# A change to a kernel

A Trainium2 kernel in raw Bass. Each change is traced through the code before it is run; then its result is given, and at the end why.

## The inputs

From the reference program:

~~~python
kernel_name = 'mk_early_fusion_embed_d2_tok_img1024_r4_21337b'
~~~

The reference program's inputs, by name, type and shape:

~~~text
x: float32 [16, 3, 256, 256]
x_txt: int32 [16, 128]
L0_tok_scharr: float32 [2, 1, 3, 3]
L0_txt_U: float32 [25000, 64]
L0_txt_s: float32 [64]
L0_txt_Vt: float32 [64, 256]
L0_attn_Wq: float32 [256, 256]
L0_attn_bq: float32 [256]
L0_attn_Wk: float32 [256, 256]
L0_attn_bk: float32 [256]
L0_attn_Wv: float32 [256, 256]
L0_attn_bv: float32 [256]
L0_attn_Wo: float32 [256, 256]
L0_attn_bo: float32 [256]
L0_ffn_w_router: float32 [256]
L0_ffn_w_block: float32 [256, 256]
L1_attn_a_params: float32 [128]
L1_attn_B_w: float32 [256, 256]
L1_attn_C_w: float32 [256, 256]
L1_attn_D: float32 [256]
L1_ffn_shared_w1: float32 [1024, 256]
L1_ffn_shared_b1: float32 [1024]
L1_ffn_shared_w2: float32 [256, 1024]
L1_ffn_shared_b2: float32 [256]
L1_ffn_router_w: float32 [8, 256]
L1_ffn_router_b: float32 [8]
L1_ffn_spec_w1: float32 [8, 1024, 256]
L1_ffn_spec_b1: float32 [8, 1024]
L1_ffn_spec_w2: float32 [8, 256, 1024]
L1_ffn_spec_b2: float32 [8, 256]
~~~

## The kernel

This version passes the check below. Parts that the changes do not touch are left out, as marked.

~~~python
from contextlib import ExitStack
import numpy as np
import concourse.bass as bass
from concourse import mybir
F32 = mybir.dt.float32
F32R = mybir.dt.float32r
BF16 = mybir.dt.bfloat16
I32 = mybir.dt.int32
U32 = mybir.dt.uint32
ALU = mybir.AluOpType
ACT = mybir.ActivationFunctionType
AX_X = mybir.AxisListType.X
P = 128
NB = 16
IMG = 256
D = 256
KB = D // P
NT = 3
T = NT * P
R = 64
NH, DK = 16, 16
# ... lines 22 to 25 left out
F = 1024
FB = F // P
# ... lines 28 to 34 left out
HG = 2
NU = NT * NH // HG
PAIRS = P // (HG * DK)
UPT = NH // HG
PB = 4
# ... lines 40 to 48 stand in the diff
CHAIN_STEPS = 17
# ... lines 50 to 52 left out
        self.sem, self.per, self.start, self.steps = sem, per, start, 0
    def at(self, b, n):
        return b * self.per + (n + self.start)
def build(nc, t):
    with ExitStack() as ctx:
# ... lines 58 to 60 left out
        def signal(name, per):
            signals.append(Signal(ctx.enter_context(nc.semaphore(name)), per, 1))
            return signals[-1]
        def dma_signal(name, per):
            return Signal(ctx.enter_context(nc.semaphore(name)), per, 0)
        ps = ctx.enter_context(nc.psum_tensor("ps", [P, 8, 512], F32))
        ident = sb("ident", [P, P])
        ident_bf = sb("ident_bf", [P, P], BF16)
        mask_bf = sb("mask_bf", [P, 2, 2 * P], BF16)
        ones9 = sb("ones9", [P, P])
        tap = sb("tap", [P, 18])
        tap_edge = sb("tap_edge", [3, 2, 3])
        band = sb("band", [P, 2, 3, P])
        band_edge = sb("band_edge", [3, 2, 2, P])
        wq = sb("wq", [P, KB, D])
        wk = sb("wk", [P, KB, D])
# ... lines 77 to 82 left out
        vt = sb("vt", [R, D])
        s_col = sb("s_col", [R, 1])
# ... lines 85 to 93 left out
        before = sb("before", [P, NT, T], BF16)
        after = sb("after", [P, NT, T], BF16)
# ... lines 96 to 124 left out
        gates = sb("gates", [P, 3, NT])
# ... lines 126 to 130 left out
        gray = room("gray", [P, 2, IMG + 2])
        halo = room("halo", [3, 2, IMG])
        edges = room("edges", [P, 2, 2 * IMG])
        ub = room("ub", [P, P])
        usT = room("usT", [R, P])
# ... lines 136 to 138 left out
        xn = room("xn", [P, NT, D])
        xT = room("xT", [P, KB, T])
        q_full = xn[:].rearrange("p i d -> p (i d)").rearrange("p (k t) -> p k t", k=KB)
        q_hi = room("q_hi", [P, KB, T], F32R)
        q_lo = room("q_lo", [P, KB, T], F32R)
        k_hi = room("k_hi", [P, KB, T], F32R)
# ... lines 145 to 147 left out
        vaug = room("vaug", [P, NT, NH, VW])
        sumv = room("sumv", [P, D])
        mx = room("mx", [P, 2, HG])
        prob = room("prob", [P, PB, HG, 2 * P])
        pT = room("pT", [P, 2, HG, 2, P])
        rden = room("rden", [P, NH])
        ctx_t = room("ctx_t", [P, 4, P])
# ... lines 155 to 210 left out
        slot_dram = nc.dram_tensor("slot_rows", (P * NE * TILES, 2), I32, kind="Internal").ap()
# ... lines 212 to 222 left out
        gray_ready = signal("gray_ready", 1)
        halo_loaded = dma_signal("halo_loaded", 96)
        conv_done = signal("conv_done", 2)
        abs_done = signal("abs_done", 2)
        h_ready = signal("h_ready", 1)
        ub_ready = signal("ub_ready", 1)
# ... lines 229 to 234 stand in the diff
        proj_done = signal("proj_done", 3)
        q_ready = signal("q_ready", 1)
        k_ready = signal("k_ready", 1)
        parts_ready = signal("parts_ready", 1)
        stacked = [dma_signal(f"stacked{g}", 16 * 3 * (1 + HG)) for g in range(PAIRS)]
        v_ready = signal("v_ready", 1)
        sumv_done = signal("sumv_done", 1)
        sumv_ready = signal("sumv_ready", 1)
        hbo_ready = signal("hbo_ready", 1)
        head_step = signal("head_step", 3)
        head_stats_ready = signal("head_stats_ready", 1)
# ... lines 246 to 252 stand in the diff
        pv_done = signal("pv_done", NU)
        ctx_ready = signal("ctx_ready", NT)
        ctx_turned = signal("ctx_turned", NT)
        pv_read = signal("pv_read", NT)
        cx_ready = signal("cx_ready", NT)
        cx_turned = signal("cx_turned", NT)
# ... lines 259 to 265 stand in the diff
        block_done = signal("block_done", 2)
        block_ready = signal("block_ready", 2)
        u_done = signal("u_done", 1)
        u_read = signal("u_read", 1)
# ... lines 270 to 286 left out
        hid_ready = signal("hid_ready", FB)
# ... lines 288 to 291 left out
        slots_cleared = dma_signal("slots_cleared", 0)
        diff_ready = signal("diff_ready", 1)
        ratio_ready = signal("ratio_ready", 1)
# ... lines 295 to 351 left out
        def _(sp):
# ... lines 353 to 370 left out
            def store_h4(b):
                sp.wait_ge(h4_ready.sem, h4_ready.at(b, 1))
                rows = t["out"][0:NB * T].rearrange("(b i p) d -> b p i d", b=NB, i=NT)
                sp.dma_start(rows[bass.ds(b, 1)].rearrange("o p i d -> p (o i) d"), h4[:]).then_inc(h4_stored.sem, 16)
                sp.wait_ge(h4_stored.sem, h4_stored.at(b, 16))
                sp.sem_inc(h4_sent.sem, 1)
            def stack(b):
                def put(g, n, q, k):
                    if q is not None:
                        sp.dma_start(qs[2 * DK * n:2 * DK * (n + 1), g].bitcast(F32),
                                     q[2 * DK * g:2 * DK * (g + 1)].bitcast(F32)).then_inc(stacked[g].sem, 16)
                    for j in range(HG if k is not None else 0):
                        r = DK * (HG * g + j)
                        sp.dma_start(ks[DK * (HG * n + j):DK * (HG * n + j + 1), g, :, j].bitcast(F32),
                                     k[r:r + DK].bitcast(F32)).then_inc(stacked[g].sem, 16)
                sp.wait_ge(q_ready.sem, q_ready.at(b, 1))
                sp.wait_ge(zeros_ready.sem, zeros_ready.at(0, 1))
# ... lines 388 to 408 stand in the diff
            sp.dma_start(slot_dram.rearrange("(p n) k -> p n k", p=P), t["no_slot"]).then_inc(slots_cleared.sem, 16)
            sp.dma_start(flat[:], t["no_slot"][:, 0:FLAT]).then_inc(slots_cleared.sem, 16)
            sp.wait_ge(zeros_ready.sem, zeros_ready.at(0, 1))
# ... lines 412 to 422 stand in the diff
            sp.dma_start(table[:], slot_dram.rearrange("(p n) k -> p n k", p=P)).then_inc(route_loaded.sem, 16)
            def load_weights(e):
                for dst, src in ((w1_raw, t["w1"]), (w2_raw, t["w2"])):
                    sp.dma_start(dst[:], src[bass.ds(e, 1)].rearrange("o p k n -> (o p) k n")
# ... lines 427 to 451 left out
        def _(pool):
# ... lines 453 to 462 left out
            def link(ins, steps, b):
                steps.steps += 1
                ins.then_inc(steps.sem, 1)
                pool.wait_ge(steps.sem, steps.at(b, steps.steps))
            def residual(b):
                pool.wait_ge(h_ready.sem, h_ready.at(b, 1))
                pool.wait_ge(h1_ready.sem, h1_ready.at(b, 0))
                for i in range(NT):
                    ins = pool.tensor_tensor(hbo[:, i], h[:, i], bo_row[:], ALU.add)
                ins.then_inc(hbo_ready.sem, 1)
# ... lines 473 to 492 left out
            def head_deviations(b):
                head_pool_step.steps = 0
                deviations(ln, head_stats_ready, head_rstd_ready, head_pool_step, b, 0)
# ... lines 496 to 515 left out
            def dispatch(b):
                pool.wait_ge(slot_ready.sem, slot_ready.at(b, 1))
                pool.sem_inc(pool_go.sem, 1)
                for k in range(2):
                    for i in range(NT):
                        n = k * NT + i
                        pool.indirect_dma_start(slot_dram, bass.IndirectOffsetOnAxis(row_i[:, n:n + 1], axis=0),
# ... lines 523 to 551 stand in the diff
                pool.tensor_tensor(w2_lo[half][:], w2_raw[:], w2_hi[half][:], ALU.subtract).then_inc(w_split.sem, 1)
# ... lines 553 to 589 left out
        def _(act):
            act.wait_ge(loaded.sem, loaded.at(0, NLOAD))
            act.wait_ge(u_gathered.sem, u_gathered.at(0, 16 * NB))
            act.wait_ge(set_up.sem, set_up.at(0, NSET))
# ... lines 594 to 608 stand in the diff
                for dst in (q_hi, q_full):
                    for m in range(KB):
# ... lines 611 to 616 stand in the diff
                    act.wait_ge(turned.sem, turned.at(b, u + 1))
                    act.wait_ge(pv_done.sem, pv_done.at(b, max(u - 1, 0)))
                    act.activation(pT[:, u % 2, :, k0:2, :],
                                   ps[:, 2 + u % 2, :].rearrange("p (h k q) -> p h k q", h=2, k=2)[:, :, k0:2, :],
# ... lines 621 to 634 stand in the diff
                    act.wait_ge(wo_done.sem, wo_done.at(b, i))
                    act.activation(cxT[:], ps[:, 5, 0:D].rearrange("p (k q) -> p k q", k=KB), ACT.Copy
                                   ).then_inc(cxT_ready.sem, 1)
            def turned_rows(b, n):
# ... lines 639 to 645 left out
                act.activation(xcT[:], ps[:, 6:8, 0:T], ACT.Copy).then_inc(xcT_ready.sem, 1)
            def block_outputs(b, n):
                act.wait_ge(block_done.sem, block_done.at(b, n + 1))
                if n == 0:
                    act.activation(srow[:], ps[:, 7, 0:T], ACT.Copy).then_inc(block_ready.sem, 1)
                else:
                    act.activation(g[:].rearrange("p i d -> p (i d)"),
                                   ps[:, 6:8, :].rearrange("p a c -> p (a c)")[:, 0:NT * D], ACT.Gelu_apprx_tanh
                                   ).then_inc(block_ready.sem, 1)
            def hidden_layer(b, f):
                if f == 0:
                    act.wait_ge(down_done.sem, down_done.at(b, 0))
# ... lines 658 to 665 stand in the diff
                        if s in (BLOCK + 1, BLOCK + 2):
# ... lines 667 to 703 stand in the diff
            act.wait_ge(bounds_ready.sem, bounds_ready.at(0, 1))
            def hidden(q, half, e):
                lo, hi = expert_bounds(act, e)
                with act.Fori(lo, hi) as j:
                    act.wait_ge(b_loaded[half].sem, b_loaded[half].at(q, 32))
                    act.wait_ge(edown_done.sem, edown_done.at(j, 0))
                    for f in range(FB):
                        act.wait_ge(eup_done.sem, eup_done.at(j, f + 1))
                        act.activation(hid_hi[:, f], ps[:, f % 4, 0:CHUNK], ACT.Gelu_apprx_tanh,
                                       bias=b1[half][:, f:f + 1])
                        act.wait_ge(elo_ready.sem, elo_ready.at(j, max(f - 3, 0)))
                        act.activation(hid_full[:, f % 4], ps[:, f % 4, 0:CHUNK], ACT.Gelu_apprx_tanh,
                                       bias=b1[half][:, f:f + 1]).then_inc(ehid_ready.sem, 1)
# ... lines 717 to 720 left out
        def _(dve):
            def link(ins, steps, b):
                steps.steps += 1
                ins.then_inc(steps.sem, 1)
                dve.wait_ge(steps.sem, steps.at(b, steps.steps))
# ... lines 726 to 807 left out
            def make_gray(b):
                head_step.steps = 0
                dve.wait_ge(x_loaded.sem, x_loaded.at(b, 32))
                dve.wait_ge(conv_done.sem, conv_done.at(b, 0))
# ... lines 812 to 814 left out
                dve.scalar_tensor_tensor(out=gray[:, :, 1:IMG + 1], in0=xin[:, :, 2], scalar=GRAY[2], in1=xin[:, :, 0],
                                         op0=ALU.mult, op1=ALU.add).then_inc(gray_ready.sem, 1)
# ... lines 817 to 829 stand in the diff
                dve.wait_ge(xT_turned.sem, xT_turned.at(b, 0))
# ... lines 831 to 837 stand in the diff
                    ins = dve.tensor_scalar(k_hi[:, m], ps[:, 2 + m, 0:T], bk[:, m:m + 1], None, ALU.add)
                ins.then_inc(k_ready.sem, 1)
                dve.wait_ge(k_ready.sem, k_ready.at(b, 1))
                for m in range(KB):
                    dve.scalar_tensor_tensor(out=k_lo[:, m], in0=ps[:, 2 + m, 0:T], scalar=bk[:, m:m + 1],
# ... lines 843 to 868 stand in the diff
                    dve.wait_ge(ctx_turned.sem, ctx_turned.at(b, i + 1))
                    link(dve.reciprocal(rden[:], pv[:, :, DK]), att_step, b)
                    dve.wait_ge(cx_turned.sem, cx_turned.at(b, i))
                    dve.tensor_tensor(cx[:].rearrange("p (h d) -> p h d", h=NH), pv[:, :, 0:DK],
                                      rden[:].unsqueeze(2).to_broadcast([P, NH, DK]),
                                      ALU.mult).then_inc(pv_read.sem, 1)
                    dve.wait_ge(pv_read.sem, pv_read.at(b, i + 1))
                    dve.wait_ge(sumv_ready.sem, sumv_ready.at(b, 1))
                    dve.tensor_tensor(cx[:], cx[:], sumv[:], ALU.add).then_inc(cx_ready.sem, 1)
# ... lines 878 to 884 left out
            def chain_scale(b, n):
                dve.wait_ge(xc_turned.sem, xc_turned.at(b, n))
                dve.wait_ge(rstd_ready.sem, rstd_ready.at(b, n + 1))
                normalise(hc, xc, lnc).then_inc(xc_ready.sem, 1)
# ... lines 889 to 987 left out
            def shared_sum(b):
                dve.wait_ge(h4_sent.sem, h4_sent.at(b, 0))
                dve.wait_ge(hb2_ready.sem, hb2_ready.at(b, 1))
                dve.wait_ge(down_done.sem, down_done.at(b, 1))
                dve.tensor_tensor(h4[:].rearrange("p i d -> p (i d)"), hb2[:].rearrange("p i d -> p (i d)"),
                                  ps[:, 6:8, :].rearrange("p a c -> p (a c)")[:, 0:NT * D], ALU.add
                                  ).then_inc(h4_ready.sem, 1)
            def slot_rows(b):
# ... lines 996 to 1011 left out
                dve.tensor_tensor(pay[:, 1, :, 1].bitcast(F32), gates[:, 1], pay[:, 0, :, 1].bitcast(F32), ALU.mult)
                link(dve.scalar_tensor_tensor(out=row_f[:], in0=rank_i[:, 1], scalar=float(NE * TILES), in1=rank_i[:, 2],
                                              op0=ALU.mult, op1=ALU.add), slot_step, b)
                dve.tensor_copy(pay[:, :, :, 0], tok[:].unsqueeze(1).to_broadcast([P, 2, NT]))
                link(dve.scalar_tensor_tensor(out=row_i[:], in0=pick[:].rearrange("p k i -> p (k i)"),
# ... lines 1017 to 1064 stand in the diff
            dve.wait_ge(totals_done.sem, totals_done.at(0, 1))
            link(dve.tensor_copy(total[:], ps[:, 0, 0:NE]), route_step, 0)
            link(dve.tensor_tensor(over[:], total[:].unsqueeze(2).to_broadcast([P, NE, RAMP]),
                                   ramp[:].unsqueeze(1).to_broadcast([P, NE, RAMP]), ALU.is_gt), route_step, 0)
            link(dve.tensor_reduce(chunks[:, 0], over[:], AX_X, ALU.add), route_step, 0)
# ... lines 1070 to 1124 left out
        def _(pe):
# ... lines 1126 to 1131 left out
                              start=(j == 0), stop=(j == KB - 1))
# ... lines 1133 to 1183 stand in the diff
                if s < NU:
                    i, g = s // UPT, s % UPT
                    c0 = 0 if i else P
                    keys = slice((i - 1) * P + c0, (i + 1) * P)
# ... lines 1188 to 1194 stand in the diff
                              ).then_inc(scores_done.sem, 1)
                if TURN <= s < NU + TURN:
                    u = s - TURN
                    pe.wait_ge(exp_done.sem, exp_done.at(b, u + 1))
                    pe.wait_ge(pT_ready.sem, pT_ready.at(b, max(u - 1, 0)))
# ... lines 1200 to 1203 left out
                    ins.then_inc(turned.sem, 1)
# ... lines 1205 to 1231 left out
                if s >= UPT + PV + 4 and (s - UPT - PV - 4) % UPT == 0:
                    i = (s - UPT - PV - 4) // UPT
                    pe.wait_ge(cxT_ready.sem, cxT_ready.at(b, i + 1))
                    for k in range(KB):
                        ins = pe.matmul(ps[:, 5, D:2 * D], cxT[:, k], wo[:, k], start=(k == 0), stop=(k == KB - 1))
# ... lines 1237 to 1247 stand in the diff
                ins.then_inc(xc_turned.sem, 1)
# ... lines 1249 to 1253 left out
            def up(b, f):
                if f == 1:
                    pe.wait_ge(logit_read.sem, logit_read.at(b, 1))
                pe.wait_ge(hid_ready.sem, hid_ready.at(b, max(f - 1, 0)))
                for k in range(KB):
# ... lines 1259 to 1276 stand in the diff
                for i in range(1, NT):
                    pe.matmul(ps[:, 5, i * NE:w], ones_bf[:], flat_hot[:, 0:w - i * NE], start=False, stop=False)
# ... lines 1279 to 1287 stand in the diff
                        pe.matmul(ps[:, 7, 0:T], wr_bc[:, k], xcT[:, k], start=(k == 0), stop=(k == KB - 1))
                    block_tile(0)
                    block_tile(1).then_inc(block_done.sem, 1)
                if s == BLOCK + 2:
                    pe.wait_ge(block_ready.sem, block_ready.at(b, 1))
                    block_tile(2).then_inc(block_done.sem, 1)
                if s == TURN1 + 2:
                    pe.wait_ge(xcT_ready.sem, xcT_ready.at(b, 2))
                    for m in range(2):
                        for k in range(KB):
# ... lines 1298 to 1362 stand in the diff
# ... lines 1363 to 1442 left out
    scale = np.where(r == 0, 1.0, 2.0) / D
# ... lines 1444 to 1460 left out
~~~

## The check

Each version is built for the chip and then run in the instruction-level simulator with its race detector on. The run must end, and the outputs must be finite and agree with the reference within bounds. A version can fail by a data race, a semaphore race, a deadlock, NaN or inf, wrong values, a read of memory that it has not written, or a refusal by the build. The simulator fills memory that was never written with NaN and refuses most reads of bytes that still belong to an earlier tile. The race detector takes semaphore waits and drains, with what follows from them, as order. Queue order serves between TensorE's matmuls and transposes, except in the row-tile case below; on another engine it does not order a compute instruction's write after an earlier compute instruction's read, whatever the distance. It also counts as data races, when nothing orders them, two engines on one PSUM bank and 32-partition quadrant, reads included; two matmuls from different row tiles of one tiling mode into one bank and quadrant; and two Pool instructions in which different Q7 cores both read or both write the same 16 partitions, the cores being counted from each operand's start partition. A wait on an engine's compute instruction covers its earlier compute instructions. Most reads of SBUF or PSUM bytes last written under another tensor's name are refused, padding included.

## Change 1, to the kernel above

~~~diff
--- before.py
+++ after.py
@@ -40,9 +40,10 @@
 TURN, PV = 2, 3
 SLOTS = NU + PV + 6
 VW = 2 * DK
-TURN0, BLOCK, RANK = 1, 3, 5
-TURN1, STATE, OUT = 14, 16, 20
-TURN2, GRAY_AT, CONV, UP = 24, 19, 25, 27
+RANKS, TURN0, BLOCK, RANK = 0, 2, 4, 6
+DOWN, TEXT, GRAY_AT, TURN1 = 8, 8, 13, 15
+STATE, CONV, OUT = 17, 18, 22
+ROWS, TURN2, UP = 22, 26, 28
 NEWTON = 3
 GUESS = 0x5F3759DF - 2 ** 30 - 2 ** 22
 LN_STEPS = 1 + 4 * NEWTON
@@ -229,6 +230,7 @@
         uT_ready = signal("uT_ready", 1)
         usT_ready = signal("usT_ready", 1)
         text_done = signal("text_done", 1)
+        text_read = signal("text_read", 1)
         xn_ready = signal("xn_ready", 1)
         xT_turned = signal("xT_turned", 1)
         xT_ready = signal("xT_ready", 1)
@@ -246,7 +248,7 @@
         head_rstd_ready = signal("head_rstd_ready", 1)
         head_pool_step = signal("head_pool_step", LN_STEPS)
         scores_done = signal("scores_done", NU)
-        sub_done = signal("sub_done", NU)
+        max_done = signal("max_done", NU)
         exp_done = signal("exp_done", NU)
         turned = signal("probs_turned", NU)
         pT_ready = signal("pT_ready", NU)
@@ -259,7 +261,7 @@
         cxT_ready = signal("cxT_ready", NT)
         wo_done = signal("wo_done", NT)
         h1_ready = signal("h1_ready", NT)
-        att_step = signal("attention_step", NU + NT)
+        att_step = signal("attention_step", NT)
         xc_ready = signal("xc_ready", 3)
         xc_turned = signal("xc_turned", 3)
         xcT_ready = signal("xcT_ready", 3)
@@ -388,21 +390,25 @@
                 for g in range(PAIRS):
                     put(g, 0, q_hi, None)
                     put(g, 2, q_hi, None)
+                sp.wait_ge(k_ready.sem, k_ready.at(b, 1))
+                for g in range(PAIRS):
+                    put(g, 0, None, k_hi)
+                    put(g, 1, None, k_hi)
                 sp.wait_ge(parts_ready.sem, parts_ready.at(b, 1))
                 for g in range(PAIRS):
-                    put(g, 0, None, k_hi)
-                    put(g, 1, q_lo, k_hi)
+                    put(g, 1, q_lo, None)
                     put(g, 2, None, k_lo)
-            def sequence(b, chain, head):
+            def sequence(b, late, chain, head):
                 if head:
                     load_image(b + 1)
+                if late:
+                    store_h4(b - 2)
+                if head:
                     load_halo(b + 1)
                 if chain:
                     store_rows(b - 1)
                 if head:
                     stack(b + 1)
-                if chain:
-                    store_h4(b - 1)
             load_image(0)
             for dst, src in late_loads:
                 sp.dma_start(dst[:], src).then_inc(late_loaded.sem, 16)
@@ -412,11 +418,13 @@
             sp.dma_start(xn_dram[NB * T:].rearrange("(k p) d -> p k d", p=P), h4[:, 0:2]).then_inc(slots_cleared.sem, 16)
             load_halo(0)
             stack(0)
-            sequence(0, False, True)
-            with sp.Fori(1, NB - 1) as b:
-                sequence(b, True, True)
-            sequence(NB - 1, True, False)
-            sequence(NB, True, False)
+            sequence(0, False, False, True)
+            sequence(1, False, True, True)
+            with sp.Fori(2, NB - 1) as b:
+                sequence(b, True, True, True)
+            sequence(NB - 1, True, True, False)
+            sequence(NB, True, True, False)
+            sequence(NB + 1, True, False, False)
             sp.wait_ge(h4_sent.sem, h4_sent.at(NB, 0))
             sp.dma_start(ramp[:], t["ramp"].partition_broadcast(P)).then_inc(route_loaded.sem, 16)
             sp.wait_ge(pay_free.sem, pay_free.at(NB, 0))
@@ -523,29 +531,33 @@
                                                 pay[:, k, i], None).then_inc(slot_stored.sem, 16)
                 pool.wait_ge(slot_stored.sem, slot_stored.at(b, slot_stored.per))
                 pool.sem_inc(pay_free.sem, 1)
-            def sequence(b, att, chain, head):
+            def sequence(b, att, late, chain, head):
+                if late:
+                    dispatch(b - 2)
                 if chain:
                     chain_deviations(b - 1, 1)
                     direct_term(b - 1)
                     states(b - 1)
+                if head:
+                    head_deviations(b + 1)
+                if chain:
                     chain_deviations(b - 1, 2)
                     shared_residual(b - 1)
-                if head:
-                    head_deviations(b + 1)
-                    residual(b + 1)
                 if att:
                     chain_deviations(b, 0)
-                if chain:
-                    dispatch(b - 1)
+                if head:
+                    residual(b + 1)
             head_deviations(0)
             residual(0)
-            sequence(0, True, False, True)
+            pool.wait_ge(slots_cleared.sem, slots_cleared.at(0, 48))
+            sequence(0, True, False, False, True)
             pool.wait_ge(late_loaded.sem, late_loaded.at(0, NLATE))
-            pool.wait_ge(slots_cleared.sem, slots_cleared.at(0, 48))
-            with pool.Fori(1, NB - 1) as b:
-                sequence(b, True, True, True)
-            sequence(NB - 1, True, True, False)
-            sequence(NB, False, True, False)
+            sequence(1, True, False, True, True)
+            with pool.Fori(2, NB - 1) as b:
+                sequence(b, True, True, True, True)
+            sequence(NB - 1, True, True, True, False)
+            sequence(NB, False, True, True, False)
+            sequence(NB + 1, False, True, False, False)
             def split_weights(half, e, off):
                 pool.wait_ge(hi_ready.sem, hi_ready.at(e, off + 1))
                 pool.tensor_tensor(w1_lo[half][:], w1_raw[:], w1_hi[half][:], ALU.subtract)
@@ -594,15 +606,18 @@
             def text_rows(b):
                 act.wait_ge(uT_ready.sem, uT_ready.at(b, 0))
                 act.activation(ub[:, 0:R], u_all[:, bass.ds(b, 1), :], ACT.Copy).then_inc(ub_ready.sem, 1)
+            def magnitude(b, i):
+                if i == 0:
+                    act.wait_ge(h_ready.sem, h_ready.at(b, 0))
+                act.wait_ge(conv_done.sem, conv_done.at(b, i + 1))
+                act.activation(edges[:, i], ps[:, 6 + i], ACT.Abs, scale=0.5).then_inc(abs_done.sem, 1)
             def magnitudes(b):
-                act.wait_ge(h_ready.sem, h_ready.at(b, 0))
                 for i in range(2):
-                    act.wait_ge(conv_done.sem, conv_done.at(b, i + 1))
-                    act.activation(edges[:, i], ps[:, i], ACT.Abs, scale=0.5).then_inc(abs_done.sem, 1)
+                    magnitude(b, i)
             def projections(b):
                 act.wait_ge(xT_turned.sem, xT_turned.at(b, 1))
                 act.wait_ge(proj_done.sem, proj_done.at(b, 0))
-                act.activation(xT[:], ps[:, 2:4, 0:T], ACT.Copy).then_inc(xT_ready.sem, 1)
+                act.activation(xT[:], ps[:, 6:8, 0:T], ACT.Copy).then_inc(xT_ready.sem, 1)
             def queries(b):
                 act.wait_ge(proj_done.sem, proj_done.at(b, 1))
                 act.wait_ge(scores_done.sem, scores_done.at(b, 0))
@@ -611,6 +626,12 @@
                         ins = act.activation(dst[:, m], ps[:, m, 0:T], ACT.Identity, bias=bq[:, m:m + 1], scale=SCALE)
                 ins.then_inc(q_ready.sem, 1)
             def unit(b, s):
+                if s >= UPT + PV and (s - UPT - PV) % UPT == 0:
+                    i = (s - UPT - PV) // UPT
+                    act.wait_ge(pv_done.sem, pv_done.at(b, UPT * (i + 1)))
+                    act.wait_ge(ctx_turned.sem, ctx_turned.at(b, i))
+                    act.activation(ctx_t[:].rearrange("p g q -> p (g q)"), ps[:, 4], ACT.Copy
+                                   ).then_inc(ctx_ready.sem, 1)
                 if TURN <= s < NU + TURN:
                     u = s - TURN
                     k0 = 0 if u >= UPT else 1
@@ -621,14 +642,13 @@
                                    ACT.Copy).then_inc(pT_ready.sem, 1)
                 if s < NU:
                     w = slice(0 if s >= UPT else P, 2 * P)
-                    act.wait_ge(sub_done.sem, sub_done.at(b, s + 1))
-                    act.activation(prob[:, s % PB, :, w], prob[:, s % PB, :, w], ACT.Exp).then_inc(exp_done.sem, 1)
-                if s >= UPT + PV and (s - UPT - PV) % UPT == 0:
-                    i = (s - UPT - PV) // UPT
-                    act.wait_ge(pv_done.sem, pv_done.at(b, UPT * (i + 1)))
-                    act.wait_ge(ctx_turned.sem, ctx_turned.at(b, i))
-                    act.activation(ctx_t[:].rearrange("p g q -> p (g q)"), ps[:, 4], ACT.Copy
-                                   ).then_inc(ctx_ready.sem, 1)
+                    act.wait_ge(max_done.sem, max_done.at(b, s + 1))
+                    act.wait_ge(turned.sem, turned.at(b, max(s - PB + 1, 0)))
+                    for hh in range(HG):
+                        ins = act.activation(prob[:, s % PB, hh, w],
+                                             ps[:, s % 2, hh * 2 * P + w.start:(hh + 1) * 2 * P], ACT.Exp,
+                                             bias=mx[:, s % 2, hh:hh + 1])
+                    ins.then_inc(exp_done.sem, 1)
                 if s >= UPT + PV + 3 and (s - UPT - PV - 3) % UPT == 0:
                     i = (s - UPT - PV - 3) // UPT
                     act.wait_ge(cx_turned.sem, cx_turned.at(b, i + 1))
@@ -658,8 +678,15 @@
                 act.wait_ge(up_done.sem, up_done.at(b, f + 1))
                 act.activation(hid[:, f], ps[:, 6 + f % 2, 0:T], ACT.Gelu_apprx_tanh, bias=sb1[:, f:f + 1]
                                ).then_inc(hid_ready.sem, 1)
-            def sequence(b, att, chain, head):
+            def gate_ratio(b):
+                act.wait_ge(diff_ready.sem, diff_ready.at(b, 1))
+                act.activation(gates[:, 1], gates[:, 0], ACT.Exp).then_inc(ratio_ready.sem, 1)
+            def sequence(b, att, late, chain, head):
                 for s in range(SLOTS):
+                    if head and s in (CONV + 2, CONV + 4):
+                        magnitude(b + 1, (s - CONV) // 2 - 1)
+                    if head and s == ROWS + 3:
+                        projections(b + 1)
                     if chain:
                         if s in (TURN0, TURN1, TURN2):
                             turned_rows(b - 1, (TURN0, TURN1, TURN2).index(s))
@@ -667,37 +694,29 @@
                             block_outputs(b - 1, s - BLOCK - 1)
                     if att:
                         unit(b, s)
-                    if chain:
-                        if UP <= s < UP + FB:
-                            hidden_layer(b - 1, s - UP)
-                    if head and s == CONV - 1:
+                    if late and s == RANKS:
+                        gate_ratio(b - 2)
+                    if head and s == TEXT - 1:
                         text_rows(b + 1)
-                    if head and s == CONV:
-                        magnitudes(b + 1)
-                rest = range(SLOTS - UP, FB) if chain else ()
-                for f in rest[:1]:
-                    hidden_layer(b - 1, f)
-                if head:
-                    projections(b + 1)
-                for f in rest[1:2]:
-                    hidden_layer(b - 1, f)
-                if head:
-                    queries(b + 1)
-                for f in rest[2:]:
-                    hidden_layer(b - 1, f)
+                    if head and s == TURN2:
+                        queries(b + 1)
+                    if chain and UP <= s < UP + FB:
+                        hidden_layer(b - 1, s - UP)
                 if chain:
-                    act.wait_ge(diff_ready.sem, diff_ready.at(b - 1, 1))
-                    act.activation(gates[:, 1], gates[:, 0], ACT.Exp).then_inc(ratio_ready.sem, 1)
+                    for f in range(SLOTS - UP, FB):
+                        hidden_layer(b - 1, f)
             text_rows(0)
             magnitudes(0)
             projections(0)
             queries(0)
-            sequence(0, True, False, True)
+            sequence(0, True, False, False, True)
             act.wait_ge(late_loaded.sem, late_loaded.at(0, NLATE))
-            with act.Fori(1, NB - 1) as b:
-                sequence(b, True, True, True)
-            sequence(NB - 1, True, True, False)
-            sequence(NB, False, True, False)
+            sequence(1, True, False, True, True)
+            with act.Fori(2, NB - 1) as b:
+                sequence(b, True, True, True, True)
+            sequence(NB - 1, True, True, True, False)
+            sequence(NB, False, True, True, False)
+            gate_ratio(NB - 1)
             act.wait_ge(w_loaded.sem, w_loaded.at(0, 32))
             act.activation(w1_hi[0][:], w1_raw[:], ACT.Copy)
             act.activation(w2_hi[0][:], w2_raw[:], ACT.Copy).then_inc(hi_ready.sem, 1)
@@ -817,13 +836,15 @@
             def make_text(b):
                 dve.wait_ge(uT_ready.sem, uT_ready.at(b, 1))
                 dve.wait_ge(text_done.sem, text_done.at(b, 0))
-                dve.tensor_scalar(usT[:], ps[0:R, 2, 0:P], s_col[:], None, ALU.mult).then_inc(usT_ready.sem, 1)
+                dve.tensor_scalar(usT[:], ps[0:R, 7, D:D + P], s_col[:], None, ALU.mult).then_inc(usT_ready.sem, 1)
+            def text_in(b):
+                dve.wait_ge(hbo_ready.sem, hbo_ready.at(b, 0))
+                dve.wait_ge(text_done.sem, text_done.at(b, 1))
+                dve.tensor_copy(h[:, 2], ps[:, 7, D:2 * D]).then_inc(text_read.sem, 1)
             def make_rows(b):
                 dve.wait_ge(abs_done.sem, abs_done.at(b, 2))
-                dve.wait_ge(hbo_ready.sem, hbo_ready.at(b, 0))
-                dve.tensor_tensor(h[:, 0:2], edges[:, :, 0:IMG], edges[:, :, IMG:2 * IMG], ALU.add)
-                dve.wait_ge(text_done.sem, text_done.at(b, 1))
-                dve.tensor_copy(h[:, 2], ps[:, 2, D:2 * D]).then_inc(h_ready.sem, 1)
+                dve.wait_ge(text_read.sem, text_read.at(b, 1))
+                dve.tensor_tensor(h[:, 0:2], edges[:, :, 0:IMG], edges[:, :, IMG:2 * IMG], ALU.add).then_inc(h_ready.sem, 1)
                 dve.wait_ge(h_ready.sem, h_ready.at(b, 1))
                 statistics(h, ln, head_stats_ready, head_step, b)
             def normalise_rows(b):
@@ -831,7 +852,7 @@
                 dve.wait_ge(head_rstd_ready.sem, head_rstd_ready.at(b, 1))
                 normalise(h, xn, ln).then_inc(xn_ready.sem, 1)
                 assert head_step.steps == head_step.per
-            def keys_and_values(b):
+            def keys(b):
                 dve.wait_ge(proj_done.sem, proj_done.at(b, 2))
                 dve.wait_ge(scores_done.sem, scores_done.at(b, 0))
                 for m in range(KB):
@@ -843,26 +864,23 @@
                                              in1=k_hi[:, m], op0=ALU.add, op1=ALU.subtract)
                 dve.wait_ge(q_ready.sem, q_ready.at(b, 1))
                 dve.tensor_tensor(q_lo[:], q_full[:], q_hi[:], ALU.subtract).then_inc(parts_ready.sem, 1)
+            def values_in(b):
                 dve.wait_ge(proj_done.sem, proj_done.at(b, 3))
                 dve.wait_ge(pv_done.sem, pv_done.at(b, 0))
                 for i in range(NT):
-                    src = ps[:, 4, i * D:(i + 1) * D] if i < 2 else ps[:, 5, 0:D]
+                    src = ps[:, 4, i * D:(i + 1) * D] if i < 2 else ps[:, 3, 0:D]
                     ins = dve.tensor_tensor(vaug[:, i, :, 0:DK], src.rearrange("p (h d) -> p h d", h=NH),
                                             bv_row[:].rearrange("p (h d) -> p h d", h=NH), ALU.add)
                 ins.then_inc(v_ready.sem, 1)
             def values_sum(b):
                 dve.wait_ge(sumv_done.sem, sumv_done.at(b, 1))
-                dve.tensor_copy(sumv[:], ps[:, 5, D:2 * D]).then_inc(sumv_ready.sem, 1)
+                dve.tensor_copy(sumv[:], ps[:, 3, D:2 * D]).then_inc(sumv_ready.sem, 1)
             def unit(b, s):
                 if s < NU:
                     w = slice(0 if s >= UPT else P, 2 * P)
                     sc = ps[:, s % 2, :].rearrange("p (h k) -> p h k", h=2)[:, :, w]
-                    n = 2 * P - w.start
                     dve.wait_ge(scores_done.sem, scores_done.at(b, s + 1))
-                    link(dve.tensor_reduce(mx[:, s % 2], sc, AX_X, ALU.max), att_step, b)
-                    dve.wait_ge(turned.sem, turned.at(b, max(s - PB + 1, 0)))
-                    dve.tensor_tensor(prob[:, s % PB, :, w], sc, mx[:, s % 2].unsqueeze(2).to_broadcast([P, HG, n]),
-                                      ALU.subtract).then_inc(sub_done.sem, 1)
+                    dve.tensor_reduce(mx[:, s % 2], sc, AX_X, ALU.max, negate=True).then_inc(max_done.sem, 1)
                 if s >= UPT + PV + 2 and (s - UPT - PV - 2) % UPT == 0:
                     i = (s - UPT - PV - 2) // UPT
                     pv = ps[:, 5, :].rearrange("p (h d) -> p h d", h=NH)
@@ -1017,48 +1035,58 @@
                                               scalar=float(TILES), in1=row_f[:], op0=ALU.mult, op1=ALU.add), slot_step, b)
                 dve.tensor_scalar(tok[:], tok[:], float(T), None, ALU.add).then_inc(slot_ready.sem, 1)
                 assert slot_step.steps == slot_step.per
-            def sequence(b, att, chained, head, first=False):
+            def sequence(b, att, late, chained, head, first=False):
                 att_step.steps = 0
                 for s in range(SLOTS):
                     if first and s == 1:
                         eigenvalues()
                     if first and 2 <= s < 2 + (T - 1).bit_length():
                         powers(2 ** (s - 2))
+                    if late and s == DOWN + 6:
+                        shared_sum(b - 2)
                     if chained:
                         chain(b - 1, s)
                     if att:
                         unit(b, s)
+                    if late and s == RANKS + 1:
+                        slot_rows(b - 2)
+                    if head and s == TEXT + 1:
+                        make_text(b + 1)
+                    if head and s == TEXT + 3:
+                        text_in(b + 1)
                     if head and s == GRAY_AT:
                         make_gray(b + 1)
-                    if head and s == CONV + 1:
-                        make_text(b + 1)
-                    if head and s == CONV + 2:
+                    if head and s == ROWS:
                         make_rows(b + 1)
-                    if head and s == CONV + 4:
+                    if head and s == ROWS + 2:
                         normalise_rows(b + 1)
-                if head:
-                    keys_and_values(b + 1)
+                    if head and s == UP:
+                        keys(b + 1)
+                    if head and s == UP + 3:
+                        values_in(b + 1)
                 if att:
                     chain_start(b, chained)
-                    chain_scale(b, 0)
-                if chained:
-                    shared_sum(b - 1)
-                if chained:
-                    slot_rows(b - 1)
                 if head:
                     values_sum(b + 1)
+                if att:
+                    chain_scale(b, 0)
             make_gray(0)
             make_text(0)
+            text_in(0)
             make_rows(0)
             normalise_rows(0)
-            keys_and_values(0)
+            keys(0)
+            values_in(0)
             values_sum(0)
-            sequence(0, True, False, True, first=True)
+            sequence(0, True, False, False, True, first=True)
             dve.wait_ge(late_loaded.sem, late_loaded.at(0, NLATE))
-            with dve.Fori(1, NB - 1) as b:
-                sequence(b, True, True, True)
-            sequence(NB - 1, True, True, False)
-            sequence(NB, False, True, False)
+            sequence(1, True, False, True, True)
+            with dve.Fori(2, NB - 1) as b:
+                sequence(b, True, True, True, True)
+            sequence(NB - 1, True, True, True, False)
+            sequence(NB, False, True, True, False)
+            slot_rows(NB - 1)
+            shared_sum(NB - 1)
             dve.wait_ge(h4_sent.sem, h4_sent.at(NB, 0))
             link(dve.memset(ones1[:], 1.0), route_step, 0)
             dve.wait_ge(route_loaded.sem, route_loaded.at(0, 32))
@@ -1133,51 +1161,57 @@
             pe.matmul(ps[:, 4, 0:1], sines[:], a_col[:], start=True, stop=True).then_inc(mats_done.sem, 1)
             pe.wait_ge(set_up.sem, set_up.at(0, NSET))
             pe.wait_ge(mats_read.sem, mats_read.at(0, 1))
-            def convolution(b):
-                pe.wait_ge(gray_ready.sem, gray_ready.at(b, 1))
-                pe.wait_ge(halo_loaded.sem, halo_loaded.at(b, 96))
-                pe.wait_ge(sub_done.sem, sub_done.at(b, 0))
-                for i in range(2):
-                    for o in range(2):
-                        dst = ps[:, i, o * IMG:(o + 1) * IMG]
-                        for dx in range(3):
-                            pe.matmul(dst, band[:, o, dx], gray[:, i, dx:dx + IMG], start=(dx == 0), stop=False)
-                        ins = pe.matmul(dst, band_edge[:, o, i], halo[:, i], start=False, stop=True)
+            def edge(b, n, chained):
+                i, o = n // 2, n % 2
+                if n == 0:
+                    pe.wait_ge(gray_ready.sem, gray_ready.at(b, 1))
+                    pe.wait_ge(halo_loaded.sem, halo_loaded.at(b, 96))
+                    pe.wait_ge(text_read.sem, text_read.at(b, 1))
+                    if chained:
+                        pe.wait_ge(u_read.sem, u_read.at(b - 2, 1))
+                dst = ps[:, 6 + i, o * IMG:(o + 1) * IMG]
+                for dx in range(3):
+                    pe.matmul(dst, band[:, o, dx], gray[:, i, dx:dx + IMG], start=(dx == 0), stop=False)
+                ins = pe.matmul(dst, band_edge[:, o, i], halo[:, i], start=False, stop=True)
+                if o == 1:
                     ins.then_inc(conv_done.sem, 1)
             def turn_text(b):
                 pe.wait_ge(ub_ready.sem, ub_ready.at(b, 1))
-                pe.wait_ge(pT_ready.sem, pT_ready.at(b, 0))
-                pe.transpose(ps[:, 2, 0:P], ub[:], ident[:]).then_inc(uT_ready.sem, 1)
+                pe.transpose(ps[:, 7, D:D + P], ub[:], ident[:]).then_inc(uT_ready.sem, 1)
             def text(b):
                 pe.wait_ge(usT_ready.sem, usT_ready.at(b, 1))
-                pe.matmul(ps[:, 2, D:2 * D], usT[:], vt[:], start=True, stop=True).then_inc(text_done.sem, 1)
+                pe.matmul(ps[:, 7, D:2 * D], usT[:], vt[:], start=True, stop=True).then_inc(text_done.sem, 1)
             def turn_rows(b):
                 pe.wait_ge(xn_ready.sem, xn_ready.at(b, 1))
                 for k in range(KB):
                     for i in range(NT):
-                        ins = pe.transpose(ps[:, 2 + k, i * P:(i + 1) * P], xn[:, i, k * P:(k + 1) * P], ident[:])
+                        ins = pe.transpose(ps[:, 6 + k, i * P:(i + 1) * P], xn[:, i, k * P:(k + 1) * P], ident[:])
                 ins.then_inc(xT_turned.sem, 1)
-            def queries_and_keys(b):
+            def project(b, w, first):
+                for m in range(KB):
+                    for k in range(KB):
+                        ins = pe.matmul(ps[:, first + m, 0:T], w[:, k, m * P:(m + 1) * P], xT[:, k],
+                                        start=(k == 0), stop=(k == KB - 1))
+                ins.then_inc(proj_done.sem, 1)
+            def queries(b):
                 pe.wait_ge(xT_ready.sem, xT_ready.at(b, 1))
-                pe.wait_ge(abs_done.sem, abs_done.at(b, 2))
-                for w, first in ((wq, 0), (wk, 2)):
-                    for m in range(KB):
-                        for k in range(KB):
-                            ins = pe.matmul(ps[:, first + m, 0:T], w[:, k, m * P:(m + 1) * P], xT[:, k],
-                                            start=(k == 0), stop=(k == KB - 1))
-                    ins.then_inc(proj_done.sem, 1)
+                pe.wait_ge(exp_done.sem, exp_done.at(b, 0))
+                project(b, wq, 0)
+            def keys(b):
+                pe.wait_ge(pT_ready.sem, pT_ready.at(b, 0))
+                project(b, wk, 2)
             def values(b):
                 pe.wait_ge(ctx_ready.sem, ctx_ready.at(b, 0))
-                pe.wait_ge(h1_ready.sem, h1_ready.at(b, 0))
+                pe.wait_ge(parts_ready.sem, parts_ready.at(b, 1))
                 for i in range(NT):
-                    dst = ps[:, 4, i * D:(i + 1) * D] if i < 2 else ps[:, 5, 0:D]
+                    dst = ps[:, 4, i * D:(i + 1) * D] if i < 2 else ps[:, 3, 0:D]
                     for k in range(KB):
                         ins = pe.matmul(dst, xT[:, k, i * P:(i + 1) * P], wv[:, k], start=(k == 0), stop=(k == KB - 1))
                 ins.then_inc(proj_done.sem, 1)
             def values_sum(b):
                 pe.wait_ge(v_ready.sem, v_ready.at(b, 1))
                 for i in range(NT):
-                    ins = pe.matmul(ps[:, 5, D:2 * D].rearrange("p (h d) -> p h d", h=NH), ones9[:], vaug[:, i, :, 0:DK],
+                    ins = pe.matmul(ps[:, 3, D:2 * D].rearrange("p (h d) -> p h d", h=NH), ones9[:], vaug[:, i, :, 0:DK],
                                     start=(i == 0), stop=(i == NT - 1))
                 ins.then_inc(sumv_done.sem, 1)
             def unit(b, s):
@@ -1188,7 +1222,7 @@
                     m, r = g // PAIRS, g % PAIRS
                     if s < PAIRS:
                         pe.wait_ge(stacked[r].sem, stacked[r].at(b, stacked[r].per))
-                    pe.wait_ge(sub_done.sem, sub_done.at(b, max(s - 1, 0)))
+                    pe.wait_ge(exp_done.sem, exp_done.at(b, max(s - 1, 0)))
                     dst = ps[:, s % 2, :].rearrange("p (h k) -> p h k", h=2)[:, :, c0:2 * P]
                     pe.matmul(dst, qs[:, r, m, i * P:(i + 1) * P], ks[:, r, m, :, keys], start=True, stop=False)
                     pe.matmul(dst, ident_bf[:], mask_bf[:, :, c0:2 * P], start=False, stop=True
@@ -1237,11 +1271,17 @@
                     ins.then_inc(wo_done.sem, 1)
             def tile_out(i):
                 return ps[:, 6 + i // 2, (i % 2) * D:(i % 2 + 1) * D]
-            def turn_chain(b, n):
+            def turn_chain(b, n, head):
                 pe.wait_ge(xc_ready.sem, xc_ready.at(b, n + 1))
                 pe.wait_ge(xcT_ready.sem, xcT_ready.at(b, n))
                 if n == 0:
+                    pe.wait_ge(hid_ready.sem, hid_ready.at(b, 0))
+                if n == 1:
                     pe.wait_ge(h4_ready.sem, h4_ready.at(b, 0))
+                    if head:
+                        pe.wait_ge(text_read.sem, text_read.at(b + 2, 1))
+                if n == 2 and head:
+                    pe.wait_ge(xT_ready.sem, xT_ready.at(b + 2, 1))
                 for k in range(KB):
                     for i in range(NT):
                         ins = pe.transpose(ps[:, 6 + k, i * P:(i + 1) * P], xc[:, i, k * P:(k + 1) * P], ident[:])
@@ -1259,18 +1299,23 @@
                     ins = pe.matmul(ps[:, 6 + f % 2, 0:T], sw1[:, k, f * P:(f + 1) * P], xcT[:, k],
                                     start=(k == 0), stop=(k == KB - 1))
                 ins.then_inc(up_done.sem, 1)
-            def down(b, i):
-                pe.wait_ge(hid_ready.sem, hid_ready.at(b, FB))
-                for f in range(FB):
+            def down(b, n, chained, head):
+                i, half = n // 2, n % 2
+                if n == 0:
+                    pe.wait_ge(hid_ready.sem, hid_ready.at(b, FB))
+                    if chained:
+                        pe.wait_ge(block_ready.sem, block_ready.at(b + 1, 2))
+                if n == 4 and head:
+                    pe.wait_ge(text_read.sem, text_read.at(b + 3, 1))
+                for f in range(half * FB // 2, (half + 1) * FB // 2):
                     ins = pe.matmul(tile_out(i), hid[:, f, i * P:(i + 1) * P], sw2[:, f],
                                     start=(f == 0), stop=(f == FB - 1))
-                if i == NT - 1:
+                if n == 2 * NT - 1:
                     ins.then_inc(down_done.sem, 1)
-            def slot_ranks(b, alone):
+            def slot_ranks(b):
                 pe.wait_ge(hot_ready.sem, hot_ready.at(b, 1))
                 pe.wait_ge(cnt_ready.sem, cnt_ready.at(b, 0))
-                if alone:
-                    pe.wait_ge(h1_ready.sem, h1_ready.at(b + 1, NT))
+                pe.wait_ge(h1_ready.sem, h1_ready.at(min(b + 2, NB) if isinstance(b, int) else b + 2, 0))
                 flat_hot = hot2[:].rearrange("p i e -> p (i e)")
                 w = NT * NE
                 pe.matmul(ps[:, 5, 0:w], ltri[:], flat_hot, start=True, stop=False)
@@ -1279,9 +1324,9 @@
                 pe.matmul(ps[:, 5, 0:w].rearrange("p (i e) -> p i e", i=NT), ones_bf[:],
                           cnt[:].unsqueeze(1).to_broadcast([P, NT, NE]), start=False, stop=True
                           ).then_inc(rank_done.sem, 1)
-            def chain(b, s):
+            def chain(b, s, head):
                 if s in (TURN0, TURN1, TURN2):
-                    turn_chain(b, (TURN0, TURN1, TURN2).index(s))
+                    turn_chain(b, (TURN0, TURN1, TURN2).index(s), head)
                 if s == BLOCK:
                     pe.wait_ge(xcT_ready.sem, xcT_ready.at(b, 1))
                     for k in range(KB):
@@ -1298,65 +1343,79 @@
                             ins = pe.matmul(ps[:, 6 + m, 0:T], fb[:, k, m * P:(m + 1) * P], xcT[:, k],
                                             start=(k == 0), stop=(k == KB - 1))
                     ins.then_inc(u_done.sem, 1)
-                if s == OUT:
+            def state_out(b, head):
+                    if head:
+                        pe.wait_ge(abs_done.sem, abs_done.at(b + 2, 2))
                     pe.wait_ge(state_re.sem, state_re.at(b, 1))
                     pe.wait_ge(state_im.sem, state_im.at(b, 1))
                     for i in range(NT):
                         pe.matmul(tile_out(i), st[:, 0, i * P:(i + 1) * P], ce[:, 0], start=True, stop=False)
                         ins = pe.matmul(tile_out(i), st[:, 1, i * P:(i + 1) * P], ce[:, 1], start=False, stop=True)
                     ins.then_inc(ssm_done.sem, 1)
-                if s == TURN2 + 1:
+            def logits(b):
                     pe.wait_ge(xcT_ready.sem, xcT_ready.at(b, 3))
                     for i in range(NT):
                         for k in range(KB):
                             ins = pe.matmul(ps[:, 7, i * NE:(i + 1) * NE], xcT[:, k, i * P:(i + 1) * P], rw[:, k],
                                             start=(k == 0), stop=(k == KB - 1))
                     ins.then_inc(logit_done.sem, 1)
-                if UP <= s < UP + FB:
-                    up(b, s - UP)
-            def sequence(b, att, chained, head):
+            def sequence(b, att, late, chained, head):
                 for s in range(SLOTS):
                     if chained:
-                        chain(b - 1, s)
+                        chain(b - 1, s, head)
                     if att:
                         unit(b, s)
-                    if head and s == CONV:
-                        convolution(b + 1)
+                    if late and s == RANKS:
+                        slot_ranks(b - 2)
+                    if head and s == TEXT:
                         turn_text(b + 1)
-                    if head and s == CONV + 1:
+                    if head and s == TEXT + 2:
                         text(b + 1)
+                    if late and DOWN <= s < DOWN + 6:
+                        down(b - 2, s - DOWN, chained, head)
+                    if head and CONV <= s < CONV + 4:
+                        edge(b + 1, s - CONV, chained)
+                    if chained and s == OUT:
+                        state_out(b - 1, head)
+                    if head and s == ROWS + 2:
+                        turn_rows(b + 1)
+                    if head and s == TURN2:
+                        queries(b + 1)
+                    if chained and s == TURN2 + 1:
+                        logits(b - 1)
+                    if head and s == TURN2 + 1:
+                        keys(b + 1)
+                    if chained and UP <= s < UP + FB:
+                        up(b - 1, s - UP)
+                    if head and s == UP + 2:
+                        values(b + 1)
                 rest = range(SLOTS - UP, FB) if chained else ()
                 for f in rest[:1]:
                     up(b - 1, f)
                 if head:
-                    turn_rows(b + 1)
-                for f in rest[1:2]:
+                    values_sum(b + 1)
+                for f in rest[1:]:
                     up(b - 1, f)
-                if head:
-                    queries_and_keys(b + 1)
-                    values(b + 1)
-                for f in rest[2:]:
-                    up(b - 1, f)
-                if chained:
-                    for i in range(NT):
-                        down(b - 1, i)
-                if head:
-                    values_sum(b + 1)
-                if chained:
-                    slot_ranks(b - 1, att and not head)
-            convolution(0)
-            turn_text(0)
-            text(0)
+            for n in range(4):
+                if n == 0:
+                    turn_text(0)
+                    text(0)
+                edge(0, n, False)
             turn_rows(0)
-            queries_and_keys(0)
+            queries(0)
+            keys(0)
             values(0)
             values_sum(0)
-            sequence(0, True, False, True)
+            sequence(0, True, False, False, True)
             pe.wait_ge(late_loaded.sem, late_loaded.at(0, NLATE))
-            with pe.Fori(1, NB - 1) as b:
-                sequence(b, True, True, True)
-            sequence(NB - 1, True, True, False)
-            sequence(NB, False, True, False)
+            sequence(1, True, False, True, True)
+            with pe.Fori(2, NB - 1) as b:
+                sequence(b, True, True, True, True)
+            sequence(NB - 1, True, True, True, False)
+            sequence(NB, False, True, True, False)
+            slot_ranks(NB - 1)
+            for n in range(2 * NT):
+                down(NB - 1, n, False, False)
             pe.wait_ge(cnt_ready.sem, cnt_ready.at(NB, 0))
             pe.matmul(ps[:, 0, 0:NE], ones_bf[:], cnt[:], start=True, stop=True).then_inc(totals_done.sem, 1)
             pe.wait_ge(bounds_ready.sem, bounds_ready.at(0, 1))
~~~

### Trace

1. The diff, hunk by hunk.
   - Slot constants: RANKS 0, TURN0 2, BLOCK 4, RANK 6, DOWN and TEXT 8, GRAY_AT 13, TURN1 15, STATE 17, CONV 18, OUT and ROWS 22, TURN2 26, UP 28. NT=3, NH=16, HG=2 give NU=24, UPT=8, SLOTS=33.
   - Signals: `text_read` is new, `max_done` replaces `sub_done`, and `att_step` drops to NT per batch.
   - sp: k_hi stacking moves earlier; `store_h4` is two batches late.
   - pool: dispatch is two batches late; head and chain deviations are reordered.
   - act: Abs and xT read banks 6 and 7; Exp reads banks 0/1 with bias mx; `gate_ratio` and `queries` move.
   - dve: text uses bank 7, v uses banks 4 and 3, the max is negated, and the late parts are re-slotted.
   - pe: the convolution is split into edges on banks 6/7; down, ranks, state_out, logits and projections are re-slotted.

2. Softmax. DVE writes `mx[:, s % 2]` with `negate=True` and increments max_done. ACT waits `max_done.at(b, s + 1)` and reads ps bank s%2 and mx. The next write of mx[s%2] is unit s+2, where DVE waits `scores_done.at(b, s+3)`. PE issues scores s+2 after `exp_done.at(b, max(s+2-1,0))` = s+1 exps, which covers exp s. So mx and the bank are both closed. DVE and ACT never share a bank: DVE's max s+1 is in the other bank, and exp s follows max s. prob[s%4] is rewritten after `turned.at(b, s-3)`, covering unit s-4. For s<4 the base is all turns of the earlier batch. Closed.

3. Does ACT's order deadlock inside unit? At ACT slot s, `turned(u+1)` with u=s-2 needs PE slot s, which waits exp_done u+1=s-1, done at ACT slot s-2. Scores s on PE waits exp s-1, issued at ACT slot s-1. The ctx copy at s=11 waits pv_done 8; PE issues the pv of unit s-3 by slot s, so unit 7 falls at PE slot 10. These close, subject to PE lines left out.

4. Bank 6/7 order in steady sequence b: chain batch c=b-1, late l=b-2, head h=b+1. PE order: TURN0 at 2, block at 4 to 6, text at 8 to 10, down at 8 to 13, TURN1 at 15, up-state at 17, edges at 18 to 21, state_out at 22, turn_rows at 24, TURN2 at 26, logits at 27, up at 28 onward.
   - TURN0 waits `hid_ready.at(c, 0)`, i.e. all Gelus of c-1. Those read banks 6/7. Closed.
   - Block tiles write after xcT 1; the tail of the block is read with block_ready 2.
   - turn_text writes bank 7, columns D to D+P, at slot 8, before down. It waits only ub_ready. Bank 7 may still be under ACT's Gelu of `block_outputs(b - 1, 1)`, which reads `ps[:, 6:8]`, columns 0 to 767. Is turn_text ordered after it? ub_ready comes from ACT `text_rows` at s == TEXT-1 = 7. ACT block_outputs come at s = BLOCK+1=5 and 6, earlier on ACT. A wait on an engine's compute instruction covers its earlier compute instructions, so it closes.

5. Text and down. PE slot 8 runs turn_text, then down n=0, which waits `block_ready.at(b+1, 2)` for the argument b-2, i.e. batch c. Down n=0,1 write tile_out(0), bank 6 columns 0 to 255; n=2,3 write tile_out(1), bank 6; n=4,5 write tile_out(2), bank 7 columns 0 to 255. DVE's make_text and text_in read bank 7 only. text at PE slot 10 waits usT_ready, so make_text has finished. At n=4 (slot 12) PE waits `text_read.at(b + 3, 1)` = batch b-2+3 = h. Closed.
   - Zero regions: text's `start=True` clears bits on bank 7, before n=4. In bank 6, n=0,1 complete before n=2 starts. Closed.
   - uT lies at D:D+P and text overwrites it after the read. Closed.

6. DVE in the slots: make_text at s=9, text_in at 11, shared_sum at s=14. text_in needs `hbo_ready.at(b, 0)` for h, so residual h-1 = b. Pool issues residual(b) at the end of sequence b-1, after chain_deviations(b-1, 0), which waits for DVE's chain_start statistics at the end of DVE sequence b-1. No cycle. text_in writes h[:,2] for h; does it disturb h readers? normalise of batch b is on DVE before; DVE order alone is no order after a read, but h was also read by Pool residual, closed by hbo_ready, and xn_ready(b) is reached through residual's waits? Pool residual waits h_ready only. The DVE normalise read finished before xn_ready, PE turn_rows, xT and proj followed, and DVE waited proj_done. Closed.

7. Edges. n=0 waits gray, halo, `text_read.at(h,1)` and `u_read.at(b-2,1)` with its b = h, i.e. c. u_read closes banks 6/7 at slot 17. The down result in banks 6/7 must be read by DVE shared_sum before TURN1: `if n == 1: pe.wait_ge(h4_ready.sem, h4_ready.at(b, 0))`, argument c, i.e. all through l. Closed. For b=1, c=0: at(0,0) is the start value, with late false. Passes.

8. state_out waits `abs_done.at(b + 2, 2)` with argument c: batch h. ACT magnitudes fall at s=20 and 22. turn_rows(h) at PE 24 waits only xn_ready(h), and overwrites banks 6/7, which hold ssm results. Does xn_ready cover DVE's ssm reader? DVE's chain is partly hidden: it reads ssm somewhere near OUT. normalise_rows is at DVE s=24, after `chain(b - 1, s)`. If the ssm reader is issued at slots 22 to 24, xn_ready covers it. The old reading slot was OUT+something in a left-out line, so it cannot be tested. TURN2 needs xc_ready 3, downstream of that reader, and Pool's deviations.

9. Pool order: dispatch(b-2), chain_deviations 1 (c), direct, states, head_deviations(h), chain_deviations 2, shared_residual, chain_deviations(b,0), residual(h). head_deviations waits make_rows at DVE 22. states needs u at DVE near 17 to 18. xn_ready needs head_deviations, which precedes chain 2. DVE normalise at 24 therefore does not wait on chain 2. No cycle. chain 2's rstd is consumed before PE TURN2 at 26. DVE must issue statistic 2 after ssm and before 26: plausible.

10. TURN2 waits `xT_ready.at(b + 2, 1)`: ACT projections(h) at s = ROWS+3 = 25, before its turned_rows 2 at 26. Closed. projections waits `proj_done.at(h, 0)`. Fine.
   - For xT's bank, logits at 27 writes bank 7 after xcT 3. up f=1 waits logit_read. Closed.

11. PE queries(h) at slot 26, banks 0/1, waits exp_done.at(h,0) = 24 exps, ACT slot 23. DVE max reads precede those. q_ready follows on ACT at s=26 after unit; ACT `queries` waits scores_done and writes q_full, which aliases xn, read by turn_rows; proj_done follows. Closed. ACT unit 26 is last-turned u=24? No: u<24 ends at slot 25.
   - keys at 27, banks 2/3, wait pT_ready.at(h,0): pT u=23 at ACT 25. Closed.
   - values at 30, bank 4 and bank 3 columns 0 to 255, wait `ctx_ready.at(h,0)` = 3 copies; the third is at ACT s=27. `parts_ready.at(b, 1)` covers k_lo's reads of bank 3 on DVE. DVE keys at s=28 wait q_ready. Closed.
   - values needs xT, unchanged until the next proj. wv writes proj_done 3.

12. DVE values_in writes vaug at s=31 after `pv_done.at(h,0)` = all units. PE's pv u=23 is at slot 26. Closed. values_sum on PE comes after rest[:1]; bank 3 columns 256 on, while DVE has read v. Closed by v_ready. sumv on DVE comes after chain_start: `sumv` is rewritten while batch b's cx reads finished on DVE; cx_ready led to cxT, wo and h1, which chain_start uses. Closed.
   - Next batch: turned in bank 2/3 writes after sumv was read? Bank 3 is written by turn u=1 at slot 3 of the next sequence. PE waits exp_done and pT_ready only. exp_done u=1 follows ACT, which waits `max_done`, on DVE after values_sum in the previous sequence. max_done covers earlier DVE instructions, so it closes. Bank 2 and bank 4 likewise.

13. slot_ranks(l) at slot 0 uses bank 5 and waits `h1_ready.at(b + 2, 0)`, i.e. batches through b-1 done. Next writer of bank 5 is ctx-turn at about slot 12; the reader of ranks is DVE slot_rows at s=1, on DVE before later max_done. Closed. Final: slot_ranks(15) uses min(17,16)=16: at(16,0). Late slot_ranks(14) in sequence 16 uses 16. Fine. hot_ready(l) comes from DVE's chain at RANK in left-out code; is hot2 rewritten before rank_done? Routing of c happens late in sequence b, after slot_rows at s=1. `logit_done` of c follows PE's slot_ranks. Closed.

14. gate_ratio(l) on ACT at s=0 waits `diff_ready.at(l,1)`. If DVE produces diff in slot_rows at s=1, after DVE unit 0 and 1: max 1 needs scores 1, which waits exp_done.at(b,0) for s=1. In PE, max(1-1,0)=0, satisfied. ACT unit 0 precedes gate_ratio, and unit 1 waits after it. DVE then reaches slot_rows needing max 1 only. No cycle. The cumulative slot_ready then reaches Pool dispatch(l) first in Pool's sequence, and needs nothing later.

15. Wrap-up of Fori: 2 to 14, then 15, 16, and 17 for sp and pool. Pool dispatch runs b-2 = 0..15; sp store_h4 0..15. DVE shared_sum runs 0..14 in sequences 2..16, then 15. gate_ratio 0..14, then 15. PE down likewise. ACT `hidden_layer` f==0 waits down_done.at(c,0), i.e. through l, done at slot 13. Closed. DVE's hb2 for shared_sum(l): Pool shared_residual(l) came in sequence b-1, and shared_residual(c) overwrites hb2 in sequence b; its guard is in left-out lines, but chain 2 follows DVE slot 14 in order. In sequence 16, head is false and the order is the same.

16. sp: `load_image(b+1)`, store_h4(b-2), load_halo, store_rows(b-1), stack. store_h4 needs h4_ready(l) at DVE 14; halo is needed at PE 18; DVE shared_sum waits h4_sent of l-1, one sequence earlier. make_gray at 13 needs only the image. store_rows(b-1) waits chain output near TURN2, which PE reaches without stack(h). Closed. stack sends k_hi after k_ready; zeros are awaited earlier.
   - h4's initial use as a clear source (`h4[:, 0:2]`) precedes shared_sum by far, and the pool wait for slots_cleared sits before sequence 0. Does DVE know this? DVE chain work depends on Pool's batch-0 deviations, after that wait. Closed.

17. Start-up: PE edge(0) waits text_read(0); turn_text(0) and text(0) come first. DVE make_gray, make_text, text_in, make_rows match. ACT magnitudes(0) follow text_rows. No cycle.

18. Weighing. No fault is met in the printed lines. The riskiest access is turn_rows writing banks 6/7 over the ssm result at slot 24, closed by `xn_ready` only if the hidden DVE reader is issued by slot 24. Second is bank 7 shared by text and down, closed by `text_read.at(b + 3, 1)`. The forecast is a pass, with a race on a left-out reader as the main alternative.

Verdict before the run: it passes the check (chance of passing: 68 in 100).

### Result

The version passed the check. It also gave the right result on a Trainium2 chip.

## Why change 1 passed

A near version failed with a data race:

~~~text
PsumBankConflict: PSUM bank conflict (core 0): PE WRITE(ps) and the earlier DVE READ(ps) both use PSUM bank 6, partitions 0-31, and nothing orders them: the earlier instruction is DVE instruction #303 and engine PE is only synchronized with DVE instructions through #298.
Prior Instruction I-3599 : DVE TensorTensor out=[dt.float32@rot_set+1152:[[1536, 128], [1, 384]]] in=[dt.float32@ps_set+3072:[[4096, 128], [1, 384]], dt.float32@turn_set+384:[[768, 128], [1, 384]]] op=AluOpType.mult  update:S[u_read]++1
[cut]
~~~

From that version to this one:

~~~diff
--- before.py
+++ after.py
@@ -1162,5 +1162,5 @@
             pe.wait_ge(set_up.sem, set_up.at(0, NSET))
             pe.wait_ge(mats_read.sem, mats_read.at(0, 1))
-            def edge(b, n):
+            def edge(b, n, chained):
                 i, o = n // 2, n % 2
                 if n == 0:
@@ -1168,4 +1168,6 @@
                     pe.wait_ge(halo_loaded.sem, halo_loaded.at(b, 96))
                     pe.wait_ge(text_read.sem, text_read.at(b, 1))
+                    if chained:
+                        pe.wait_ge(u_read.sem, u_read.at(b - 2, 1))
                 dst = ps[:, 6 + i, o * IMG:(o + 1) * IMG]
                 for dx in range(3):
@@ -1298,5 +1300,5 @@
                                     start=(k == 0), stop=(k == KB - 1))
                 ins.then_inc(up_done.sem, 1)
-            def down(b, n, chained):
+            def down(b, n, chained, head):
                 i, half = n // 2, n % 2
                 if n == 0:
@@ -1304,4 +1306,6 @@
                     if chained:
                         pe.wait_ge(block_ready.sem, block_ready.at(b + 1, 2))
+                if n == 4 and head:
+                    pe.wait_ge(text_read.sem, text_read.at(b + 3, 1))
                 for f in range(half * FB // 2, (half + 1) * FB // 2):
                     ins = pe.matmul(tile_out(i), hid[:, f, i * P:(i + 1) * P], sw2[:, f],
@@ -1369,7 +1373,7 @@
                         text(b + 1)
                     if late and DOWN <= s < DOWN + 6:
-                        down(b - 2, s - DOWN, chained)
+                        down(b - 2, s - DOWN, chained, head)
                     if head and CONV <= s < CONV + 4:
-                        edge(b + 1, s - CONV)
+                        edge(b + 1, s - CONV, chained)
                     if chained and s == OUT:
                         state_out(b - 1, head)
@@ -1397,5 +1401,5 @@
                     turn_text(0)
                     text(0)
-                edge(0, n)
+                edge(0, n, False)
             turn_rows(0)
             queries(0)
@@ -1412,5 +1416,5 @@
             slot_ranks(NB - 1)
             for n in range(2 * NT):
-                down(NB - 1, n, False)
+                down(NB - 1, n, False, False)
             pe.wait_ge(cnt_ready.sem, cnt_ready.at(NB, 0))
             pe.matmul(ps[:, 0, 0:NE], ones_bf[:], cnt[:], start=True, stop=True).then_inc(totals_done.sem, 1)
~~~

The place most easily broken is the convolution's move to banks 6/7. At `CONV` = 18 `edge` starts writing `ps[:, 6 + i, ...]`, right after the matmuls at `TURN1 + 2` = 17 left u in `ps[:, 6 + m, 0:T]` for DVE to multiply. `edge` is called with b+1, so `pe.wait_ge(u_read.sem, u_read.at(b - 2, 1))` waits for chain batch b-1, the u just produced. The other waits do not cover this read: `text_read` comes from DVE slot 11 and `gray_ready` from DVE slot 13, both before u is made.

The near version lacked that wait. Its message names a PE write and a DVE multiply that reads `ps_set+3072` (6 × 512, bank 6) and carries `update:S[u_read]++1`. PE was synchronized with DVE only through #298, and the read is #303. Sequence 0 needs no such wait: `chained` is False.

The rule is in the message and the PSUM page: two engines on one bank and quadrant must be ordered, reads included. PE's queue order does not order PE against a DVE read. The same edit added `text_read.at(b + 3, 1)` at `n == 4` of `down`, for bank 7; the message does not name that pair. In the starting kernel the convolution wrote `ps[:, i, ...]`, banks 0/1, so it could not meet u.

The trace in hindsight. Step 7 decided it: it closed the edges over u with `u_read`, batch c; step 5 closed bank 7 with `text_read`.

False: step 3, "Scores s on PE waits exp s-1": the count is s-1, so the last unit covered is s-2. Step 6, "Pool residual waits h_ready only": it also waits `h1_ready.at(b, 0)`. Step 16, "make_gray at 13 needs only the image": it also waits `conv_done.at(b, 0)`. None changes a closing.

Steps 8, 9, 13 and 15 leaned on left-out DVE, Pool and PE lines. No printed line bears out step 13's placing of `hot_ready` at `RANK` = 6; `logits` of that chain run only at slot 27. The pass settles step 8's doubt about the ssm reader before `turn_rows` for the simulator. On the chip, the right result was reported.

To carry over. When a stage moves into PSUM banks that another engine drains, check that its first write to each bank is behind a wait that covers the last reader there, such as one on that reader's signal or on a later compute instruction of its engine, with the batch index worked out; a wait on an earlier instruction of that engine does not cover a later read.
